# A change to a kernel

A Trainium2 kernel in raw Bass. Each change is traced through the code before it is run; then its result is given, and at the end why.

## The inputs

The reference program's inputs, by name, type and shape:

~~~text
L0_attn_X: float32 [1, 4096, 256]
L0_attn_Wq: float32 [256, 256]
L0_attn_bq: float32 [256]
L0_attn_Wk: float32 [256, 256]
L0_attn_bk: float32 [256]
L0_attn_Wv: float32 [256, 256]
L0_attn_bv: float32 [256]
L0_ffn_wqkv: float32 [2, 256, 1536]
L0_ffn_q_scale: float32 [2, 64]
L0_ffn_k_scale: float32 [2, 64]
L0_ffn_wo: float32 [2, 512, 256]
L0_ffn_ln_g: float32 [2, 256]
L0_ffn_ln_b: float32 [2, 256]
L0_ffn_w1: float32 [2, 256, 1364]
L0_ffn_b1: float32 [2, 1364]
L0_ffn_w2: float32 [2, 682, 256]
L0_ffn_b2: float32 [2, 256]
L0_c: float32 [1, 256]
L0_wmod: float32 [256, 1536]
L1_attn_W_Q: float32 [256, 256]
L1_attn_W_K: float32 [256, 256]
L1_attn_W_V: float32 [256, 256]
L1_attn_W_O: float32 [256, 256]
L1_ffn_gate_w: float32 [256, 8]
L1_ffn_w1: float32 [8, 256, 1024]
L1_ffn_w2: float32 [8, 1024, 256]
L1_c: float32 [1, 256]
L1_wmod: float32 [256, 1536]
~~~

## The kernel

This version passes the check below. Parts that the changes do not touch are left out, as marked.

~~~python
from contextlib import ExitStack, contextmanager
import numpy as np
import concourse.bass as bass
from concourse import mybir
F32 = mybir.dt.float32
F16 = mybir.dt.float16
BF16 = mybir.dt.bfloat16
I32 = mybir.dt.int32
U32 = mybir.dt.uint32
ACT = mybir.ActivationFunctionType
ALU = mybir.AluOpType
AX = mybir.AxisListType
P = 128
# ... lines 14 to 17 left out
CHUNK = 512
# ... lines 19 to 22 left out
DEPTH, HEADS, DH, WINDOW = 2, 8, 64, 128
INNER = HEADS * DH
HID = D * 4 * 2 // 3
# ... lines 26 to 31 left out
EXPERTS, TOPK, EHID = 8, 1024, 1024
# ... lines 33 to 48 left out
def in_pairs(eng, count, step, slots=2):
# ... lines 50 to 52 left out
def ahead_in_pairs(eng, count, first, second, slots=2):
# ... lines 54 to 107 left out
def modulation_and_statistics(nc, m, name, c, wmod, beside=None):
    with ExitStack() as ctx:
# ... lines 110 to 117 left out
        with stage(nc, name, "c_in", "w_in", "silu", "rep", "col_mm", "row_mm", "col_ev", "row_ev", "dve", "beside", *STATISTICS) as (block, s):
# ... lines 119 to 148 left out
            def _(dve):
# ... lines 150 to 161 left out
                rows = m.modb[:, 1:6:3, :]
                dve.tensor_scalar(rows, rows, 1.0, None, ALU.add).then_inc(s["dve"], 1)
                dve.tensor_scalar(sign[:, :, :], gates, 0.0, 2.0, ALU.is_ge, ALU.mult).then_inc(s["dve"], 1)
# ... lines 165 to 169 left out
def attention0_projections(nc, m, a):
    with ExitStack() as ctx:
        def sb(name, shape, dt=F32):
            return ctx.enter_context(nc.sbuf_tensor(f"a0_{name}", shape, dt))
# ... lines 174 to 180 left out
        with stage(nc, "a0", "w_in", "normed", "turned", "ht", "mm", "high", "ev", "v", "v_high", "v_low") as (block, s):
# ... lines 182 to 213 left out
            def _(act):
                credit(act, s["ht"], s["high"], s["v_high"])
                def high(c, u):
                    act.wait_ge(s["w_in"], 16 * LOADS)
                    for n in range(2 * KD):
                        need(act, s["mm"], 6 * c + n + 1)
                        to, b = (m.qt, bcol["q"]) if n < KD else (m.kt, bcol["k"])
                        act.activation(to[:, n % KD, 0, bass.ts(c, CHUNK)], m.ps[:, 2 + n, :], ACT.Identity,
                                       bias=b[:, n % KD:n % KD + 1]).then_inc(s["high"], 1)
# ... lines 223 to 233 left out
            def _(pool):
                credit(pool, s["v_low"])
                pool.memset(m.v[:, :, D:D + V_ONES], 1.0)
                def low(c, u):
# ... lines 238 to 271 left out
def attention0(nc, m):
    Q = 2 * P
    KEY_PAIRS = N // Q
    STEPS = N // Q * KEY_PAIRS
    LESS, SOFT, LOW, WEIGH, DONE, STATS = 19, 20, 21, 23, 24, 28
    RING, PARTS, SCORE_BANKS = 24, 4, 3
# ... lines 278 to 282 left out
    with ExitStack() as ctx:
        def sb(name, shape, dt=F32):
            return ctx.enter_context(nc.sbuf_tensor(f"s0_{name}", shape, dt))
# ... lines 286 to 295 left out
        with stage(nc, "s0", "ones", "scored", "copied", "max", "merged", "turned", "top", "lowered", "diagonal", "spread", "shift", "less", "exp", "high", "low", "pv",
# ... lines 297 to 305 left out
            def _(pe):
                def score(n):
# ... lines 308 to 327 left out
                def weigh(n):
                    b, k = divmod(n, KEY_PAIRS)
                    pe.wait_ge(s["low"], n + 1)
                    if k == 0:
                        after(pe, s["gated"], 2 * (b - 1))
                    for u in range(2):
                        out = m.ps[:, OUT + 2 * (b % 2) + u, :]
                        for t in range(2):
                            high, low = (parts[:, n % PARTS, part, t, u * P:(u + 1) * P] for part in range(2))
# ... lines 337 to 352 left out
            def _(act):
# ... lines 354 to 361 left out
                def soften(n):
# ... lines 363 to 367 left out
                    act.copy(parts[:, n % PARTS, 0, :, :], now).then_inc(s["high"], 1)
# ... lines 369 to 376 left out
            def _(dve):
# ... lines 378 to 382 left out
                def low(n):
                    dve.wait_ge(s["high"], n + 1)
                    dve.tensor_tensor(parts[:, n % PARTS, 1, :, :], ring[:, n % RING, :, :], parts[:, n % PARTS, 0, :, :],
                                      ALU.subtract).then_inc(s["low"], 1)
# ... lines 387 to 436 left out
                done = (STEPS + LOW - 1 - WEIGH) // KEY_PAIRS
                for b in range(done, N // Q):
                    gate(b)
                done = (STEPS + LOW - 1 - STATS) // KEY_PAIRS
# ... lines 441 to 527 left out
def local_attention(nc, m):
# ... lines 529 to 538 left out
    with ExitStack() as ctx:
        def sb(name, shape, dt=F32):
            return ctx.enter_context(nc.sbuf_tensor(f"la_{name}", shape, dt))
# ... lines 542 to 572 left out
        def rows(h):
            return slice(h * DH, (h + 1) * DH)
        def head(r, h, g):
            return (r * 2 + h) * 2 + g
        with stage(nc, "la", "w_high", "w_low", "consts", "y_high", "y_low", "y_even", "y_odd", "edge", "qk_mm", "v_mm", "cs", "squares", "summed", "ss", "rnorm",
# ... lines 578 to 586 left out
            def _(sp):
# ... lines 588 to 591 left out
                def turn_k(w):
                    sp.wait_ge(s["low"], w + 1)
# ... lines 594 to 679 left out
            def _(pe):
                pe.wait_ge(s["w_low"], 2)
                pe.wait_ge(s["consts"], 1)
                def find(w, r):
# ... lines 684 to 689 left out
                    for g in range(2):
                        for i, (own, key) in enumerate(TERMS):
                            for h in range(2):
                                mm = pe.matmul(m.ps[:, FOUND + h, g * 2 * P + first * P:(g + 1) * 2 * P],
                                               qt[rows(h), w % SLOTS, own, 2 * r + g, 0, :],
                                               kt[rows(h), w % SLOTS, key, 2 * r + g, first:2, :].rearrange("p b k -> p (b k)"),
                                               start=(i == 0), stop=(i == len(TERMS) - 1), skip_group_check=True)
                    mm.then_inc(s["found"], 1)
                def score(w, r):
# ... lines 699 to 710 left out
                    for g in range(2):
                        for i, (own, key) in enumerate(TERMS):
                            for h in range(2):
                                mm = pe.matmul(m.ps[:, SCORE + h, g * 2 * P:(g * 2 + blocks) * P], kt[rows(h), w % SLOTS, key, 2 * r + g, 1, :],
                                               qt[rows(h), w % SLOTS, own, 2 * r + g, 0:blocks, :].rearrange("p b q -> p (b q)"),
                                               start=False, stop=(i == len(TERMS) - 1), skip_group_check=True)
                    mm.then_inc(s["score"], 1)
                def project(w, n):
                    at = EDGE + w % RING * P
                    terms = [(k, p, q) for k in range(KD) for p, q in TERMS]
                    for i, (k, p, q) in enumerate(terms):
# ... lines 722 to 736 left out
                def weigh(w, r):
# ... lines 738 to 741 left out
                    for part in range(3):
                        for i, (key, b) in enumerate(blocks):
                            for h in range(2):
                                for g in range(2):
                                    to = (2 * h + g) * QUARTER
                                    col = (2 * (2 * r + g) + h) * DH + part * QUARTER
                                    by = ones[:, :] if part == 2 else v[:, key % SLOTS, col:col + QUARTER]
                                    mm = pe.matmul(m.ps[to:to + QUARTER, OUT, part * P:(part + 1) * P], by, weights[:, key % 2, r, h, g, b, :],
                                                   start=(i == 0), stop=(i == len(blocks) - 1), tile_position=(0, to), skip_group_check=True)
                    mm.then_inc(s["pv"], 1)
                def project_o(w):
# ... lines 753 to 755 left out
                    for i, (k, p, q) in enumerate(terms):
                        mm = pe.matmul(m.ps[:, V_BANK, 0:D], ot[:, p, k, :], wo[:, q, k, :], start=(i == 0), stop=(i == len(terms) - 1))
                    mm.then_inc(s["proj"], 1)
                def step(i):
                    if exists(i + 2):
                        find(i + 2, 0)
                    if exists(i):
                        score(i, 0)
                    if exists(i + 4):
                        project_q(i + 4)
                    if exists(i + 2):
                        find(i + 2, 1)
# ... lines 768 to 771 left out
                    if exists(i):
                        score(i, 1)
# ... lines 774 to 780 left out
            def _(act):
# ... lines 782 to 784 left out
                def soften(w, r):
                    act.wait_ge(s["score"], ROUNDS * w + r + 1)
# ... lines 787 to 796 left out
                def queries_for_before(w):
                    landed(act, q_in, w)
                    after(act, s["score"], ROUNDS * (w - SLOTS))
# ... lines 800 to 808 left out
                def high(w):
# ... lines 810 to 812 left out
                    act.copy(parts[:, w % 2, :, 0, :], straight[:, w % 2, :].rearrange("p (n e) -> p n e", n=2)).then_inc(s["high"], 1)
                def square(w):
# ... lines 815 to 824 left out
                def step(i):
# ... lines 826 to 831 left out
                    if exists(i + 3):
                        high(i + 3)
                    if exists(i + 4):
                        square(i + 4)
# ... lines 836 to 845 left out
            def _(dve):
                for n, (whole, to) in enumerate(((m.wqkv, wqkv), (m.wo, wo))):
# ... lines 848 to 850 left out
                def find(w, r):
# ... lines 852 to 864 left out
                def low(w):
                    dve.wait_ge(s["high"], w + 1)
                    dve.tensor_tensor(parts[:, w % 2, :, 1, :], straight[:, w % 2, :].rearrange("p (n e) -> p n e", n=2), parts[:, w % 2, :, 0, :],
                                      ALU.subtract).then_inc(s["low"], 1)
                def rotate(w):
# ... lines 870 to 872 left out
                    after(dve, s["low"], w - 1)
# ... lines 874 to 878 left out
                    for half in range(2):
                        here, there = slice(half * HALF, (half + 1) * HALF), slice((1 - half) * HALF, (2 - half) * HALF)
# ... lines 881 to 903 left out
                def step(i):
                    if exists(i + 2):
                        find(i + 2, 0)
                    if exists(i - 1):
                        divide(i - 1, 1)
                    if exists(i + 2):
                        find(i + 2, 1)
                        take_shift(i + 2)
                    if exists(i + 3):
                        low(i + 3)
# ... lines 914 to 925 left out
def gated_mlp_statistics(nc, m, b, a, layer):
    ET, LOADS = MLP_TILES, 10
    full, rest = (ET - 1) * P, HID - (ET - 1) * P
    with ExitStack() as ctx:
        def sb(name, shape, dt=F32):
            return ctx.enter_context(nc.sbuf_tensor(f"gs_{name}", shape, dt))
# ... lines 932 to 935 left out
        own = sb("own", [P, 2, TILES])
# ... lines 937 to 940 left out
        with stage(nc, "gs", "w_in", "w_high", "w_low", "w_zeroed", "dve", "half", "zeroed", "shifted", "var", "rstd", "back", "pick", "minus", "mm", "end") as (block, s):
            last = TILES - 1
            @block.scalar
            def _(act):
# ... lines 945 to 953 left out
                for n in range(2):
                    part = b1_l[n * HID:(n + 1) * HID]
                    act.dma_start(b.b1[:, n, 0:ET - 1], part[0:full].rearrange("(t p) -> p t", p=P), allow_slow_non_contiguous=True).then_inc(s["w_in"], 16)
                    act.dma_start(b.b1[0:rest, n, ET - 1:ET], part[full:HID].rearrange("(p t) -> p t", t=1), allow_slow_non_contiguous=True).then_inc(s["w_in"], 16)
# ... lines 958 to 961 left out
            def _(pool):
# ... lines 963 to 970 left out
                pool.tensor_tensor(own[:, 1, :], own[:, 1, :], m.minus_half[:, 0:TILES], ALU.pow).then_inc(s["rstd"], 1)
            @block.sync
            def _(sp):
                sp.wait_ge(s["zeroed"], 1)
                sp.wait_ge(s["half"], 1)
                for n, src in enumerate((mean2[:, 1, :], sq[:, 1, :])):
# ... lines 977 to 979 left out
                sp.dma_start(m.next[0:P - 1, :, :], own[1:P, :, :]).then_inc(s["back"], 16)
                sp.dma_start(m.next[P - 1:P, :, 0:last], own[0:1, :, 1:TILES]).then_inc(s["back"], 16)
                sp.wait_ge(s["back"], 32)
            @block.vector
            def _(dve):
# ... lines 985 to 992 left out
                dve.tensor_tensor(sq[:, :, :], sq[:, :, :], gap[:, :, :], ALU.add).then_inc(s["half"], 1)
                dve.wait_ge(s["half"], 1)
                dve.wait_ge(s["shifted"], 64)
                first, second = mean2[:, 0, :], moved[:, 0, :]
                dve.tensor_tensor(own[:, 0, :], first, second, ALU.add).then_inc(s["dve"], 1)
                dve.tensor_tensor(gap[:, 0, :], first, second, ALU.subtract).then_inc(s["dve"], 1)
                dve.tensor_tensor(own[:, 1, :], sq[:, 0, :], moved[:, 1, :], ALU.add).then_inc(s["dve"], 1)
                dve.wait_ge(s["dve"], 8)
                dve.tensor_scalar(own[:, 0, :], own[:, 0, :], 0.5, None, ALU.mult).then_inc(s["dve"], 1)
                dve.tensor_scalar(own[:, 1, :], own[:, 1, :], 1.0 / D, LN_EPS, ALU.mult, ALU.add).then_inc(s["dve"], 1)
                dve.scalar_tensor_tensor(gap[:, 0, :], gap[:, 0, :], 0.25, gap[:, 0, :], ALU.mult, ALU.mult).then_inc(s["dve"], 1)
                dve.wait_ge(s["dve"], 11)
                dve.tensor_tensor(own[:, 1, :], own[:, 1, :], gap[:, 0, :], ALU.add).then_inc(s["var"], 1)
                dve.wait_ge(s["w_in"], 16 * LOADS)
                dve.tensor_scalar(b.b1_scaled[:, :], b.b1[:, 0, :], MLP_SCALE, None, ALU.mult)
                for n, (whole, to) in enumerate(((w1_whole, b.w1), (w2_whole, b.w2))):
# ... lines 1009 to 1011 left out
                dve.tensor_copy(m.mean[:, :], own[:, 0, :])
                dve.tensor_copy(m.rstd[:, :], own[:, 1, :])
                dve.scalar_tensor_tensor(minus[:, :], own[:, 0, 0:1], -1.0, own[:, 1, 0:1], ALU.mult, ALU.mult).then_inc(s["minus"], 1)
# ... lines 1015 to 1021 left out
def gated_mlp(nc, m, b, a, layer):
# ... lines 1023 to 1027 left out
    with ExitStack() as ctx:
        def sb(name, shape, dt=F32):
            return ctx.enter_context(nc.sbuf_tensor(f"gm_{name}", shape, dt))
# ... lines 1031 to 1036 left out
        with stage(nc, "gm", "next_in", "zeroed", "before", "normed", "turned", "ht_whole", "ht_high", "ht", "a_mm", "g_mm", "gelu",
# ... lines 1038 to 1060 left out
            def _(dve):
                credit(dve, s["normed"], s["ht"], s["hid_whole"], s["hid"], s["y"])
                def norm(c, u):
                    need(dve, s["turned"], KD * (c - 1))
                    for j in range(TPC):
                        t = bass.ts(c * TPC + j, 1)
                        for h, (mean, rstd) in enumerate(((m.mean, m.rstd), (m.next[:, 0, :], m.next[:, 1, :]))):
# ... lines 1068 to 1075 left out
                def gate(c, u):
                    def low(e):
                        need(dve, s["hid_high"], ET * c + e + 1)
                        rows = slice(0, sizes[e])
                        dve.scalar_tensor_tensor(hid[rows, u, 1, e, :], hid_whole[rows, e % 2, :], 1 / SCALE, hid[rows, u, 0, e, :],
                                                 ALU.mult, ALU.subtract).then_inc(s["hid"], 1)
                    need(dve, s["out"], TPC * (c - 1))
                    for e in range(ET):
# ... lines 1084 to 1086 left out
                        rows = slice(0, sizes[e])
                        dve.scalar_tensor_tensor(hid_whole[rows, e % 2, :], m.ps[rows, 2 + 2 * (e % 2), :], b.b1_scaled[rows, e:e + 1],
                                                 gelu[rows, e % 2, :], ALU.add, ALU.mult).then_inc(s["hid_whole"], 1)
                        if e:
                            low(e - 1)
                        if e == TURN_AT + 1 and exists(c + 1):
                            ht_low(c + 1, 1 - u)
                    low(ET - 1)
# ... lines 1095 to 1111 left out
            def _(act):
# ... lines 1113 to 1128 left out
                def gelus(c, u):
                    def high(e):
                        need(act, s["hid_whole"], ET * c + e + 1)
                        rows = slice(0, sizes[e])
                        act.activation(hid[rows, u, 0, e, :], hid_whole[rows, e % 2, :], ACT.Copy, scale=1 / SCALE).then_inc(s["hid_high"], 1)
                    for e in range(ET):
                        need(act, s["g_mm"], ET * c + e + 1)
                        need(act, s["hid_whole"], ET * c + e - 2 + 1)
                        rows = slice(0, sizes[e])
                        act.activation(gelu[rows, e % 2, :], m.ps[rows, 3 + 2 * (e % 2), :], ACT.Gelu, bias=b.b1[rows, 1, e:e + 1],
                                       scale=1 / SCALE).then_inc(s["gelu"], 1)
                        if e:
                            high(e - 1)
                        if e == TURN_AT and exists(c + 1):
                            scaled(c + 1, 1 - u)
                    high(ET - 1)
# ... lines 1145 to 1148 left out
            def _(pe):
# ... lines 1150 to 1157 left out
                def up(c, u, tiles):
                    need(pe, s["ht"], KD * (c + 1))
                    for e in tiles:
                        for part, mm_sem, free in ((1, s["g_mm"], s["gelu"]), (0, s["a_mm"], s["hid_whole"])):
                            need(pe, free, ET * c + e - 2 + 1)
                            terms = [(k, p, q) for k in range(KD) for p, q in TERMS]
                            for i, (k, p, q) in enumerate(terms):
                                mm = pe.matmul(m.ps[0:sizes[e], 2 + 2 * (e % 2) + part, :],
                                               b.w1[:, p, k, part * HID + e * P:part * HID + e * P + sizes[e]], ht[:, u, q, k, :],
                                               start=(i == 0), stop=(i == len(terms) - 1))
                            mm.then_inc(mm_sem, 1)
                def down(c, u):
                    need(pe, s["hid"], ET * (c + 1))
                    for j in range(TPC):
                        need(pe, s["y"], TPC * c + j - 2 + 1)
                        terms = [(e, p, q) for e in range(ET) for p, q in TERMS]
                        for i, (e, p, q) in enumerate(terms):
# ... lines 1175 to 1190 left out
        def sb(name, shape, dt=F32):
            return ctx.enter_context(nc.sbuf_tensor(f"gw_{name}", shape, dt))
# ... lines 1193 to 1204 left out
ROWS = 64
SHIFT_ROWS = 2
V_ROW = L1_HEADS * (L1_DH + 1)
MASKED = -1e30
KEY_PARTS = 3
KEY_CHUNKS_EARLY = 5
def load_keys(sp, m, c, loaded):
    for half in range(2):
        for part in range(KEY_PARTS):
            row = half * ROWS + part * L1_DH
            sp.dma_start(m.keys[row:row + L1_DH, :, c * CHUNK:(c + 1) * CHUNK],
                         m.qk[1, part % 2, :, c * CHUNK:(c + 1) * CHUNK]
                         .rearrange("(d pair two) t -> two d pair t", d=L1_DH, two=2)[half]).then_inc(loaded, 16)
def attention1_projections(nc, m, a):
# ... lines 1219 to 1221 left out
    with ExitStack() as ctx:
        def sb(name, shape, dt=F32):
            return ctx.enter_context(nc.sbuf_tensor(f"a1_{name}", shape, dt))
# ... lines 1225 to 1231 left out
        with stage(nc, "a1", "w_in", "table_even", "table_odd", "ones", "normed", "turned", "ht", "mm", "v_mm", "rot", "sum", "high", "low", "v", "out_0", "out_1", "out_2", "out_3", "ones_in", "keys_in") as (block, s):
            table_in, parts_out = (s["table_even"], s["table_odd"]), [s[f"out_{n}"] for n in range(OUTS)]
            @block.sync
            def _(sp):
                for n, name in enumerate(("WQ", "WK", "WV")):
                    sp.dma_start(w[:, n, :, :], a[name].rearrange("(k p) e -> p k e", p=P)).then_inc(s["w_in"], 16)
                for half in range(2):
                    row = half * ROWS + KEY_PARTS * L1_DH
                    sp.dma_start(m.keys[row:row + SHIFT_ROWS, :, :],
                                 m.ones16.unsqueeze(1).broadcast_to([SHIFT_ROWS, PAIRS, N])).then_inc(s["ones_in"], 16)
                def store(c, u):
                    for n in range(OUTS):
                        for part, made in enumerate((s["high"], s["low"])):
                            need(sp, made, OUTS * c + n + 1)
                            rows = m.qk[n // KD, part, :, :].rearrange("(d i h) t -> i d h t", d=L1_DH, i=KD)[n % KD]
                            sp.dma_start(rows[:, :, bass.ts(c, CHUNK)], parts[:, n, part, :]).then_inc(parts_out[n], 16)
# ... lines 1248 to 1269 left out
            def _(dve):
                credit(dve, s["normed"], s["rot"], s["low"])
# ... lines 1272 to 1277 left out
                def rotate(c, u):
                    dve.wait_ge(table_in[u], (c - u) * 8 + 16)
                    def low(n):
                        need(dve, s["high"], OUTS * c + n + 1)
                        dve.tensor_tensor(parts[:, n, 1, :], straight[:, n, :], parts[:, n, 0, :], ALU.subtract).then_inc(s["low"], 1)
                    for n in range(OUTS):
                        need(dve, s["mm"], OUTS * c + n + 1)
                        scale = L1_DH ** -0.5 if n < KD else 1.0
                        need(dve, s["low"], OUTS * (c - 1) + n + 1)
                        dve.scalar_tensor_tensor(straight[:, n, :], m.ps[:, 2 + n, :], scale, table[:, u, 0, :], ALU.mult, ALU.mult)
                        need(dve, s["sum"], OUTS * c + n - 2 + 1)
                        for here, there in ((slice(0, HP), slice(HP, P)), (slice(HP, P), slice(0, HP))):
# ... lines 1290 to 1292 left out
                        if n > 1:
                            low(n - 2)
                    low(OUTS - 2)
                    low(OUTS - 1)
                two_ahead_in_pairs(dve, CHUNKS, norm, rotate)
            @block.scalar
            def _(act):
                credit(act, s["ht"], s["high"], s["v"], *parts_out)
# ... lines 1301 to 1308 left out
                def high(c, u):
                    for n in range(OUTS):
                        need(act, s["sum"], OUTS * c + n + 1)
                        need(act, parts_out[n], 16 * STORES * c)
                        act.copy(parts[:, n, 0, :], straight[:, n, :]).then_inc(s["high"], 1)
# ... lines 1314 to 1317 left out
                ahead_in_pairs(act, CHUNKS, scaled, high)
                for done in parts_out:
                    need(act, done, 16 * STORES * CHUNKS)
# ... lines 1321 to 1329 left out
                        t.then_inc(s["turned"], 1)
                def products(c, u):
                    pe.wait_ge(s["w_in"], 16 * 3)
                    need(pe, s["ht"], KD * (c + 1))
                    for n in range(OUTS):
                        need(pe, s["rot"], OUTS * (c - 1) + n + 1)
                        o = n % KD
                        for k in range(KD):
                            mm = pe.matmul(m.ps[:, 2 + n, :], w[:, n // KD, k, o * P:(o + 1) * P], ht[:, u, k, :],
                                           start=(k == 0), stop=(k == KD - 1))
                        mm.then_inc(s["mm"], 1)
                    for b in range(2):
                        need(pe, s["v"], 2 * (c - 1) + b + 1)
                        for j in range(2):
                            for k in range(KD):
                                mm = pe.matmul(m.ps[:, 6 + b, j * D:(j + 1) * D], ht[:, u, k, (2 * b + j) * P:(2 * b + j + 1) * P],
                                               w[:, 2, k, :], start=(k == 0), stop=(k == KD - 1))
                        mm.then_inc(s["v_mm"], 1)
                ahead_in_pairs(pe, CHUNKS, turn, products)
def attention1_buffers(nc, ctx):
    def sb(name, shape, dt=F32):
# ... lines 1351 to 1373 stand in the diff
def unit_ends():
    ends, total = [], 0
    for _, j, _ in UNITS:
        total += TPC * (j + 1)
        ends.append(total)
    return ends
def find_steps():
    for u, (place, j, g) in enumerate(UNITS):
        for c in range(j + 1):
            for t in range(TPC):
                yield u, place, j, g, t, c
def attend_steps():
    for u, (place, j, g) in enumerate(UNITS):
        for kt in range(TPC * (j + 1)):
            yield u, place, j, g, kt
def pair_order():
    ends = unit_ends()
    steps = ends[-1]
    order, found = [], 0
    def find_until(count):
        nonlocal found
        while found < min(count, 2 * steps):
            order.append(("find", found))
# ... lines 1397 to 1399 left out
    for u, end in enumerate(ends):
        start = ends[u - 1] if u else 0
        reach = ends[u + 1] if u + 1 < len(ends) else steps
        for n in range(2 * (end - start)):
            order.append(("score", 2 * start + n))
            find_until(2 * (end + LEAD) + (n + 1) * (reach - end) // (end - start))
    return order
def attention1(nc, m, b):
# ... lines 1408 to 1413 left out
    at = {job: n for n, job in enumerate(order)}
    last = len(UNITS) - 1
    top_at = {min(at["find", 2 * end - 1] + TURN_LAG, len(order) - 1): u for u, end in enumerate(ends)}
    out_at = {at["score", 2 * end + 3]: u for u, end in enumerate(ends[:-1])}
# ... lines 1418 to 1420 left out
    with ExitStack() as ctx:
        def sb(name, shape, dt=F32):
            return ctx.enter_context(nc.sbuf_tensor(f"s1_{name}", shape, dt))
# ... lines 1424 to 1432 left out
        with stage(nc, "at", *(f"keys_{c}" for c in late), "q_even", "q_odd", "found", "max", "top", "shift_high", "shift", "top_t", "shift_t", "rows_in", "score", "exp", "pv", "o_t", "o_turned",
                   "recip", "o_now", "o_out_even", "o_out_odd") as (block, s):
            q_in, o_out = (s["q_even"], s["q_odd"]), (s["o_out_even"], s["o_out_odd"])
            def banks(job):
                slot = at[job] % SLOTS
                return 2 * slot, 2 * slot + 1
            def rows(half, count):
                return slice(half * ROWS, half * ROWS + count)
# ... lines 1441 to 1445 left out
            def _(sp):
                def load_q(place):
                    if place >= 2:
                        sp.wait_ge(s["score"], 2 * ends[GROUPS * (place - 1) - 1])
                    j = CHUNK_ORDER[place]
                    for half in range(2):
                        for n, part in enumerate((0, 0, 1)):
                            row = half * ROWS + n * L1_DH
                            sp.dma_start(b.q[row:row + L1_DH, place % 2, :, :],
                                         m.qk[0, part, :, j * CHUNK:(j + 1) * CHUNK]
                                         .rearrange("(d pair two) t -> two d pair t", d=L1_DH, two=2)[half]).then_inc(q_in[place % 2], 16)
                def load_shift(u):
                    place, j, g = UNITS[u]
                    sp.wait_ge(s["shift_t"], u + 1)
                    if place >= 2:
                        sp.wait_ge(s["score"], 2 * ends[GROUPS * (place - 2) + g])
                    for half in range(2):
                        for part in range(SHIFT_ROWS):
                            row = half * ROWS + KEY_PARTS * L1_DH + part
                            src = (part * 2 + half) * 2 * TPC
# ... lines 1466 to 1483 left out
                    if g == 0 and 1 <= place < CHUNKS - 1:
                        load_q(place + 1)
                store(last)
                for n in range(2):
                    sp.wait_ge(o_out[n], 16 * len(UNITS) // 2)
            @block.tensor
            def _(pe):
                def slot_free(n):
                    if n >= SLOTS:
                        kind, i = order[n - SLOTS]
                        pe.wait_ge(s["max" if kind == "find" else "exp"], i + 1)
                def find_max(i):
                    u, place, j, g, t, c = finds[i // 2]
                    pair = 2 * g + i % 2
                    width = CHUNK if c < j else (t + 1) * P
                    if i == 2 * ends[u] - 2 * TPC * (j + 1) and g == 0:
                        pe.wait_ge(q_in[place % 2], 16 * 2 * KEY_PARTS * (place // 2 + 1))
                        for fresh in range(max((0, *CHUNK_ORDER[:place])) + 1, j + 1):
                            if fresh in late:
                                pe.wait_ge(s[f"keys_{fresh}"], 16 * 2 * KEY_PARTS)
                    for half, bank in enumerate(banks(("find", i))):
# ... lines 1505 to 1512 stand in the diff
                    pair = 2 * g + i % 2
                    r = kt - TPC * j
                    skip = max(r, 0) * P
                    if kt == 0 and i % 2 == 0:
                        pe.wait_ge(s["rows_in"], 16 * 2 * SHIFT_ROWS * (u + 1))
                    depth = KEY_PARTS * L1_DH + SHIFT_ROWS
                    for half, bank in enumerate(banks(("score", i))):
# ... lines 1520 to 1527 stand in the diff
                    begin = max(kt - TPC * j, 2 * half) * P
                    end = (half + 1) * CHUNK // 2
                    if half == 0:
                        pe.wait_ge(s["exp"], 2 * a + 2)
                        if kt == 0 and u:
                            pe.wait_ge(s["o_t"], u)
                    if begin < end:
                        for h in range(GROUP):
                            first = kt * V_ROW + (g * GROUP + h) * (L1_DH + 1)
                            mm = pe.matmul(m.ps[h * QUAD:(h + 1) * QUAD, OUT, begin:end], m.v_flat[:, first:first + QUAD],
                                           weights[:, a % 2, h, begin:end], start=(kt == 0 and half == 0),
                                           stop=(kt == TPC * (j + 1) - 1), skip_group_check=True)
                        if half:
                            mm.then_inc(s["pv"], 1)
                def turn_top(u):
                    turn_bank_free(pe, "top", u)
                    pe.wait_ge(s["shift"], u + 1)
                    pe.transpose(m.ps[0:SHIFT_ROWS * 4 * TPC, TURN, 0:P // 2].bitcast(F16), shift[:, u % 2, :], m.ident16[:, :]).then_inc(s["top_t"], 1)
                def turn_o(u):
                    turn_bank_free(pe, "out", u)
# ... lines 1548 to 1551 left out
                for n, (kind, i) in enumerate(order):
                    if kind == "score" and i % 2 and i > 1:
                        weigh(i // 2 - 1, 0)
                    if kind == "score" and i % 2 == 0 and i > 3:
                        weigh(i // 2 - 2, 1)
                    slot_free(n)
                    if kind == "find":
                        find_max(i)
                    else:
                        score(i)
# ... lines 1562 to 1566 left out
                for half in range(2):
                    weigh(ends[-1] - 1, half)
                turn_o(last)
            @block.scalar
            def _(act):
                def soften(i):
                    u, place, j, g, kt = attends[i // 2]
                    a, pair = i // 2, i % 2
                    skip = max(kt - TPC * j, 0) * P
                    bank, end = banks(("score", i))
                    act.wait_ge(s["score"], i + 1)
                    if a >= 2:
                        act.wait_ge(s["pv"], a - 1)
                    act.activation(weights[:, a % 2, 2 * pair:2 * pair + 2, skip:CHUNK], m.ps[:, bank:end + 1, skip:CHUNK], ACT.Exp).then_inc(s["exp"], 1)
# ... lines 1581 to 1590 left out
                for n, (kind, i) in enumerate(order):
                    if kind == "score":
# ... lines 1593 to 1599 left out
            def _(dve):
                def row_max(i):
                    u, place, j, g, t, c = finds[i // 2]
                    width = CHUNK if c < j else (t + 1) * P
                    bank, end = banks(("find", i))
                    dve.wait_ge(s["found"], i + 1)
                    dve.tensor_reduce(tops[:, u % 2, :, i % 2, t, c], m.ps[:, bank:end + 1, 0:width], AX.X, ALU.max).then_inc(s["max"], 1)
# ... lines 1607 to 1622 left out
                for n, (kind, i) in enumerate(order):
                    if kind == "find":
# ... lines 1625 to 1631 left out
            def _(pool):
                for u in range(len(UNITS)):
                    high, low = (shift[:, u % 2, n * 4 * TPC:(n + 1) * 4 * TPC] for n in range(2))
# ... lines 1635 to 1637 left out
                    pool.tensor_copy(high, minus_top[:, u % 2, :]).then_inc(s["shift_high"], 1)
                    pool.wait_ge(s["shift_high"], u + 1)
                    pool.tensor_tensor(low, minus_top[:, u % 2, :], high, ALU.subtract).then_inc(s["shift"], 1)
def attention1_output(nc, m, a):
    with ExitStack() as ctx:
        def sb(name, shape, dt=F32):
            return ctx.enter_context(nc.sbuf_tensor(f"o1_{name}", shape, dt))
# ... lines 1645 to 1718 left out
        def sb(name, shape, dt=F32):
            return ctx.enter_context(nc.sbuf_tensor(f"es_{name}", shape, dt))
# ... lines 1721 to 1801 left out
def choose_tokens(nc, m):
# ... lines 1803 to 1807 left out
    with ExitStack() as ctx:
        def sb(name, shape, dt=F32):
            return ctx.enter_context(nc.sbuf_tensor(f"ct_{name}", shape, dt))
# ... lines 1811 to 1820 left out
        count = sb("count", [P, EXPERTS])
        wanted = sb("wanted", [P, EXPERTS])
        ones = sb("ones", [P, P])
        earlier = sb("earlier", [P, P])
# ... lines 1825 to 1835 left out
        part = sb("part", [P, 3, EXPERTS, TILES], BF16)
# ... lines 1837 to 1839 left out
        with stage(nc, "ct", "consts", "zeroed", "dve", "trial", "count", "sum", "kept", "rank_in", "rank_mm", "hot", "carried", "row_hot", "gather", "taken") as (block, s):
# ... lines 1841 to 1844 left out
            def _(pool):
                pool.memset(ones[:, :], 1.0)
                pool.memset(earlier[:, :], 1.0).then_inc(s["zeroed"], 1)
                pool.iota(tile[:, :], pattern=[[1, TILES]], base=0, channel_multiplier=0, allow_small_or_imprecise_dtypes=True)
                pool.iota(row[:, :], pattern=[[0, 1]], base=0, channel_multiplier=1, allow_small_or_imprecise_dtypes=True)
                pool.iota(lane[:, :], pattern=[[1, P]], base=0, channel_multiplier=0, allow_small_or_imprecise_dtypes=True)
                pool.wait_ge(s["zeroed"], 1)
                pool.affine_select(earlier[:, :], earlier[:, :], pattern=[[1, P]], compare_op=ALU.is_gt, fill=0.0, base=0,
                                   channel_multiplier=-1).then_inc(s["consts"], 1)
# ... lines 1854 to 1860 left out
            def _(pe):
                pe.wait_ge(s["consts"], 1)
                with pe.Fori(0, BITS // 2) as i:
                    pe.wait_ge(s["count"], i + 1)
                    pe.matmul(m.ps[:, 0, 0:DIGITS * EXPERTS], ones[:, :], trial_count[:, :, :].rearrange("p n e -> p (n e)"),
                              start=True, stop=True).then_inc(s["sum"], 1)
                pe.wait_ge(s["count"], BITS // 2 + 1)
                pe.matmul(m.ps[:, 0, 0:EXPERTS], ones[:, :], count[:, :], start=True, stop=True).then_inc(s["sum"], 1)
# ... lines 1869 to 1884 left out
            def _(dve):
                done = 0
                def chain(instruction):
                    nonlocal done
                    instruction.then_inc(s["dve"], 1)
                    done += 1
                    dve.wait_ge(s["dve"], done)
# ... lines 1892 to 1896 left out
                with dve.Fori(0, BITS // 2) as i:
# ... lines 1898 to 1901 left out
                    dve.tensor_tensor(trial_hits[:, :, :, :], by_expert[:, :, :].unsqueeze(1).broadcast_to([P, DIGITS, EXPERTS, TILES]),
                                      trial[:, :, :].bitcast(F32).unsqueeze(3).broadcast_to([P, DIGITS, EXPERTS, TILES]),
                                      ALU.is_ge).then_inc(s["trial"], 1)
                    dve.wait_ge(s["trial"], i * 4 + 2)
                    dve.tensor_reduce(trial_count[:, :, :], trial_hits[:, :, :, :], AX.X, ALU.add).then_inc(s["count"], 1)
                    dve.wait_ge(s["sum"], i + 1)
                    dve.tensor_scalar(enough[:, :, :].rearrange("p n e -> p (n e)"), m.ps[:, 0, 0:DIGITS * EXPERTS], float(TOPK), None,
                                      ALU.is_ge).then_inc(s["trial"], 1)
# ... lines 1910 to 1920 left out
                dve.tensor_reduce(count[:, :], hits[:, :, :], AX.X, ALU.add).then_inc(s["count"], 1)
# ... lines 1922 to 1949 left out
                for n in range(3):
                    chain(dve.tensor_copy(part[:, n, :, :], by_expert[:, :, :]))
                    if n < 2:
                        dve.tensor_tensor(by_expert[:, :, :], by_expert[:, :, :], part[:, n, :, :], ALU.subtract).then_inc(s["dve"], 1)
                        done += 1
                    x = dve.tensor_tensor(carried[:, :, :, 2 + n, :], hot4,
                                          part[:, n, :, :].unsqueeze(3).broadcast_to([P, EXPERTS, TILES, SLOT_TILES]), ALU.mult)
                    if n < 2:
                        dve.wait_ge(s["dve"], done)
                x.then_inc(s["carried"], 1)
                lanes16 = lane16[:, :].unsqueeze(1).broadcast_to([P, WIDE, P])
                with dve.Fori(0, EXPERTS) as e:
                    for g in range(GROUPS_OF_TILES):
                        if g >= 2:
                            dve.wait_ge(s["gather"], e * GROUPS_OF_TILES + g - 1)
                        tiles = slice(g * WIDE, (g + 1) * WIDE)
# ... lines 1966 to 1973 left out
def experts(nc, m, a):
# ... lines 1975 to 1978 left out
    with ExitStack() as ctx:
        def sb(name, shape, dt=F32):
            return ctx.enter_context(nc.sbuf_tensor(f"ex_{name}", shape, dt))
# ... lines 1982 to 1993 left out
        with stage(nc, "ex", "zeroed", "cleared", "w_in", "w_high", "w_low", "which", "h_even", "h_odd", "turned", "ht_high", "ht", "up", "gelu",
# ... lines 1995 to 2083 left out
            def _(pe):
# ... lines 2085 to 2094 left out
                def up(e, u, x, between=None):
# ... lines 2096 to 2100 left out
                    for f in range(FT):
                        need(pe, s["gelu"], FT * n + f - 2 + 1)
                        for i, (k, p, q) in enumerate(terms):
# ... lines 2104 to 2108 left out
                def down(e, u, x, j):
# ... lines 2110 to 2113 left out
                    for i, (f, p, q) in enumerate(terms):
# ... lines 2115 to 2128 left out
            def _(dve):
                credit(dve, s["w_low"], s["ht"], s["hid"], s["y"])
                def split(e, u):
                    for n, (whole, to) in enumerate(((w1_whole, w1), (w2_whole, w2))):
                        need(dve, s["w_high"], 2 * e + n + 1)
                        high, low = (to[:, u, i, :, :].rearrange("p k f -> p (k f)") for i in range(2))
                        dve.scalar_tensor_tensor(low, whole[:, :], SCALE, high, ALU.mult, ALU.subtract).then_inc(s["w_low"], 1)
# ... lines 2136 to 2140 left out
                def low(e, x, between=None):
# ... lines 2142 to 2153 left out
                def expert(e, u):
                    take(e, 1)
                    low(e, 0)
                    if exists(e + 1):
                        split(e + 1, 1 - u)
                    low(e, 1, lambda j: weigh(e, u, 0, j))
# ... lines 2160 to 2166 left out
def mixture_output(nc, m, out):
    with ExitStack() as ctx:
        mix = ctx.enter_context(nc.sbuf_tensor("mo_mix", [P, TILES, D], F32))
        rounded = ctx.enter_context(nc.sbuf_tensor("mo_rounded", [P, 2, TPC, D], BF16))
        with stage(nc, "mo", *(f"in{c}" for c in range(CHUNKS)), "rounded", "gated", "x", "out") as (block, s):
            mix_in = [s[f"in{c}"] for c in range(CHUNKS)]
            @block.sync
            def _(sp):
                for c in range(CHUNKS):
                    rows = slice(c * CHUNK, (c + 1) * CHUNK)
                    sp.dma_start(mix[:, c * TPC:(c + 1) * TPC, :], m.mix[rows, :].rearrange("(t p) d -> p t d", p=P)).then_inc(mix_in[c], 16)
                for c in range(CHUNKS):
                    rows = slice(c * CHUNK, (c + 1) * CHUNK)
                    sp.wait_ge(s["x"], c + 1)
                    sp.dma_start(out[rows, :].rearrange("(t p) d -> p t d", p=P), m.x[:, c * TPC:(c + 1) * TPC, :]).then_inc(s["out"], 16)
# ... lines 2182 to 2198 left out
def rotary_table():
# ... lines 2200 to 2204 left out
    base = (half_idx + f(0.4 * DH)) / f(1.4 * DH)
# ... lines 2206 to 2214 left out
def rope_table():
# ... lines 2216 to 2221 left out
    rows = [np.repeat(half, heads, axis=0) for half in (cos, cos, sin, -sin)]
# ... lines 2223 to 2234 left out
def load_x(nc, m, x, name):
    with stage(nc, name, "x_in", "zeroed", "ident", "ident16") as (block, s):
# ... lines 2237 to 2244 left out
        def _(pool):
# ... lines 2246 to 2248 left out
            pool.affine_select(m.ident[:, :], m.ident[:, :], pattern=[[-1, P]], compare_op=ALU.not_equal, fill=1.0,
                               base=0, channel_multiplier=1).then_inc(s["ident"], 1)
            pool.wait_ge(s["ident"], 1)
            pool.tensor_copy(m.ident16[:, :], m.ident[:, :]).then_inc(s["ident16"], 1)
def program(nc, a, out):
    m = Memory()
    with ExitStack() as ctx:
        def sb(name, shape, dt=F32):
            return ctx.enter_context(nc.sbuf_tensor(name, shape, dt))
        m.ps = ctx.enter_context(nc.psum_tensor("ps", [P, 8, 512], F32))
        m.x = sb("x", [P, TILES, D])
        m.ident = sb("ident", [P, P])
        m.ident16 = sb("ident16", [P, P], F16)
# ... lines 2262 to 2269 left out
        with ExitStack() as scope:
            m.qt = scope.enter_context(nc.sbuf_tensor("a0_qt", [P, KD, 2, N], F16))
            m.kt = scope.enter_context(nc.sbuf_tensor("a0_kt", [P, KD, 2, N], F16))
# ... lines 2273 to 2299 left out
        m.qk = nc.dram_tensor("qk_parts", [2, 2, D, N], F16).ap()
# ... lines 2301 to 2333 left out
~~~

## The check

Each version is built for the chip and then run in the instruction-level simulator with its race detector on. The run must end, and the outputs must be finite and agree with the reference within bounds. A version can fail by a data race, a semaphore race, a deadlock, NaN or inf, wrong values, a read of memory that it has not written, or a refusal by the build. The simulator fills memory that was never written with NaN and refuses most reads of bytes that still belong to an earlier tile.

## Change 1, to the kernel above

~~~diff
--- before.py
+++ after.py
@@ -1351,23 +1351,40 @@
         return ctx.enter_context(nc.sbuf_tensor(f"s1_{name}", shape, dt))
     b = Memory()
     b.q = sb("q", [P, 2, PAIRS, CHUNK], F16)
-    b.ident16 = sb("ident16", [P, P], BF16)
+    b.own_row = sb("own_row", [P, 2, P], BF16)
     b.later_key = sb("later_key", [P, P], BF16)
     b.later_key_t = sb("later_key_t", [P, P], BF16)
+    b.upper = sb("upper", [P, 2, ROWS], BF16)
     return b
 def attention1_constants(pool, b, done):
-    for square in (b.ident16, b.later_key, b.later_key_t):
-        z = pool.memset(square[:, :], 0.0)
-    z.then_inc(done, 1)
+    low, high = slice(0, ROWS), slice(ROWS, P)
+    pool.memset(b.own_row[:, :, :], 0.0)
+    pool.memset(b.upper[:, :, :], 0.0)
+    pool.memset(b.later_key[:, low], 0.0)
+    pool.memset(b.later_key[:, high], MASKED)
+    pool.memset(b.later_key_t[:, low], MASKED)
+    pool.memset(b.later_key_t[:, high], 0.0).then_inc(done, 1)
     pool.memset(b.q[0:SHIFT_ROWS, 0, :, :], 1.0)
     pool.wait_ge(done, 1)
-    pool.affine_select(b.ident16[:, :], b.ident16[:, :], pattern=[[-1, P]], compare_op=ALU.not_equal, fill=1.0,
+    for part, own in ((0, low), (1, high)):
+        pool.affine_select(b.own_row[:, part, own], b.own_row[:, part, own], pattern=[[-1, ROWS]], compare_op=ALU.not_equal, fill=1.0,
+                           base=0, channel_multiplier=1)
+    pool.affine_select(b.later_key[:, low], b.later_key[:, low], pattern=[[-1, ROWS]], compare_op=ALU.is_ge, fill=MASKED,
                        base=0, channel_multiplier=1)
-    pool.affine_select(b.later_key[:, :], b.later_key[:, :], pattern=[[-1, P]], compare_op=ALU.is_ge, fill=MASKED,
-                       base=0, channel_multiplier=1)
-    pool.affine_select(b.later_key_t[:, :], b.later_key_t[:, :], pattern=[[1, P]], compare_op=ALU.is_ge, fill=MASKED,
+    pool.affine_select(b.upper[:, 0, :], b.upper[:, 0, :], pattern=[[-1, ROWS]], compare_op=ALU.is_ge, fill=MASKED,
+                       base=-ROWS, channel_multiplier=1)
+    pool.affine_select(b.upper[:, 1, :], b.upper[:, 1, :], pattern=[[1, ROWS]], compare_op=ALU.is_ge, fill=MASKED,
+                       base=ROWS, channel_multiplier=-1)
+    pool.affine_select(b.later_key_t[:, high], b.later_key_t[:, high], pattern=[[1, ROWS]], compare_op=ALU.is_ge, fill=MASKED,
                        base=0, channel_multiplier=-1).then_inc(done, 1)
     pool.wait_ge(done, 2)
+    for part, own in ((0, low), (1, high)):
+        pool.affine_select(b.own_row[:, part, own], b.own_row[:, part, own], pattern=[[-1, ROWS]], compare_op=ALU.not_equal, fill=1.0,
+                           base=-ROWS, channel_multiplier=1).then_inc(done, 1)
+    pool.wait_ge(done, 4)
+    pool.tensor_copy(b.later_key[high, low], b.upper[high, 0, :])
+    pool.tensor_copy(b.later_key_t[high, high], b.upper[high, 1, :]).then_inc(done, 1)
+    pool.wait_ge(done, 5)
 CHUNK_ORDER = 0, 2, 4, 6, 7, 5, 3, 1
 UNITS = [(place, j, g) for place, j in enumerate(CHUNK_ORDER) for g in range(GROUPS)]
 LEAD = 5
@@ -1505,8 +1522,11 @@
                         mm = pe.matmul(m.ps[:, bank, 0:width], b.q[rows(half, KEY_PARTS * L1_DH), place % 2, pair, t * P:(t + 1) * P],
                                        m.keys[rows(half, KEY_PARTS * L1_DH), pair, c * CHUNK:c * CHUNK + width], start=True, stop=(c < j))
                     if c == j:
-                        for bank in banks(("find", i)):
-                            mm = pe.matmul(m.ps[:, bank, t * P:width], b.ident16[:, :], b.later_key[:, :], start=False, stop=True)
+                        for part in range(2):
+                            begin = t * P + part * ROWS
+                            for half, bank in enumerate(banks(("find", i))):
+                                mm = pe.matmul(m.ps[:, bank, begin:width], b.own_row[rows(half, ROWS), part, :], b.later_key[rows(half, ROWS), 0:width - begin],
+                                               start=False, stop=(part == 1))
                     mm.then_inc(s["found"], 1)
                 def score(i):
                     u, place, j, g, kt = attends[i // 2]
@@ -1520,8 +1540,11 @@
                         mm = pe.matmul(m.ps[:, bank, skip:CHUNK], m.keys[rows(half, depth), pair, kt * P:(kt + 1) * P],
                                        b.q[rows(half, depth), place % 2, pair, skip:CHUNK], start=True, stop=(r < 0))
                     if r >= 0:
-                        for bank in banks(("score", i)):
-                            mm = pe.matmul(m.ps[:, bank, skip:skip + P], b.ident16[:, :], b.later_key_t[:, :], start=False, stop=True)
+                        for part in range(2):
+                            count = (part + 1) * ROWS
+                            for half, bank in enumerate(banks(("score", i))):
+                                mm = pe.matmul(m.ps[:, bank, skip:skip + count], b.own_row[rows(half, ROWS), part, :],
+                                               b.later_key_t[rows(half, ROWS), P - count:P], start=False, stop=(part == 1))
                     mm.then_inc(s["score"], 1)
                 def weigh(a, half):
                     u, place, j, g, kt = attends[a]
~~~

### Trace

1. Hunks in order.
- `attention1_buffers`: `ident16` [128,128] BF16 goes. `own_row` [128,2,128] BF16 and `upper` [128,2,64] BF16 come.
- `attention1_constants`: seven memsets, seven `affine_select` calls and two `tensor_copy` calls on the pool engine. Semaphore `done` rises to 5 where it rose to 2.
- `find_max`: the diagonal mask becomes four matmuls (part 0/1 by half 0/1) into the same two banks, with K=64.
- `score`: the same, with `later_key_t` and a column count of 64 or 128.

2. Space. Per partition `ident16` was 256 bytes. `own_row` is 2·128·2 = 512 and `upper` is 2·64·2 = 256. Growth is 512 bytes. The total cannot be formed from the printed lines, and the growth is small.

3. Is the removed name still read? The printed reads of `b.ident16` were its own initialisation and the two mask matmuls, and all are replaced. `turn_top` uses `m.ident16`, a different F16 tensor built in `load_x`. The body of `turn_o` is partly left out, so no claim is made about it.

4. Initial memsets. `own_row` and `upper` are all 0. `later_key` columns 0..63 are 0 and 64..127 are MASKED. `later_key_t` columns 0..63 are MASKED and 64..127 are 0. The two halves of each square cover all 128 columns on all 128 partitions, so no byte stays unwritten. The memset of `later_key_t[:, high]` carries `.then_inc(done, 1)`, and `pool.wait_ge(done, 1)` stands before the first select. Does one increment cover the five earlier memsets? The Trainium skill's GPSIMD page says each core works through its share of one instruction before starting the next, and an instruction completes when all eight cores are done. So completion of the `later_key_t[:, high]` memset implies completion of each core's earlier shares.

5. First selects, p = partition and c = local column.
- `own_row[:, 0, low]` and `own_row[:, 1, high]`: value p − c, fill 1.0 where it is zero. Partitions 0..63 get an identity, and 64..127 stay 0 since p − c is at least 1.
- `later_key[:, low]`: keep where p − c ≥ 0. Rows 0..63 become triangular, rows 64..127 stay 0.
- `upper[:, 0, :]`: keep where p − 64 − c ≥ 0, giving a triangle for rows 64..127.
- `upper[:, 1, :]`: keep where 64 + c − p ≥ 0, the transposed triangle for those rows.
- `later_key_t[:, high]`: keep where c − p ≥ 0. Rows 0..63 are right, rows 64..127 are MASKED everywhere for now. This one raises `done` to 2.

6. Second pass. `pool.wait_ge(done, 2)` follows the last first-pass select, so the in-place reads of `own_row` are ordered by the argument of step 4. With `base=-ROWS` the value is p − 64 − c: fill 1.0 on partitions 64..127 at c = p − 64. On partitions 0..63 it is negative, never zero, so the earlier ones survive. Two increments take `done` to 3 and 4, and `wait_ge(done, 4)` needs both. The copies then overwrite `later_key[64:128, 0:64]` and `later_key_t[64:128, 64:128]` from `upper` on the same partitions, [64,64] to [64,64], both BF16 in SBUF. `done` becomes 5 and the last wait asks for 5.
Can different increments meet one of these waits? Within the function all increments come from one engine and each wait demands every increment issued so far. The call is left out, so whether another line counts on `done` is not visible. The old code also used absolute 1 and 2, which needs a semaphore starting from zero.

7. Values of the find mask. Output row m is a query in the tile, the column is a key, and a masked entry has key > query. `rows(half, ROWS)` is 0:64 or 64:128.
- t=0, part 0: begin=0, width=128, moving `later_key[·, 0:128]`. Output rows 0..63 get row m of the triangle plus MASKED in 64..127. Output rows 64..127 see zero weights.
- t=0, part 1: begin=64, count 64, moving `later_key[·, 0:64]`. Output row 64+m, key 64+n is masked for n > m. Rows 64..127 over keys 0..63 receive nothing, as they should.
- t=1: width 256, begins 128 and 192, the same picture.
- t=3: width=512, begins 384 and 448, counts 128 and 64. The writes end exactly at the bank edge.
For half 1 the operand rows 64..127 hold the same numbers thanks to step 6.

8. Values of the score mask. Output row m is a key, the column is a query, and masked means key > query.
- Part 0: count=64, moving `later_key_t[·, 64:128]` into skip:skip+64. Key m < 64 is masked where n < m. Queries 64..127 need no mask for these keys.
- Part 1: count=128, moving `later_key_t[·, 0:128]`. Keys 64..127 are MASKED for queries 0..63, then triangular.
- r=0 writes 0:128, r=1 128:256, r=3 gives skip=384 and ends at 512.
A zero weight times −1e30 gives a zero, not NaN, because −1e30 is finite in BF16. No entry is masked twice: each part has nonzero weights only on its own 64 output rows.

9. Accumulation. The diagonal group begins with a `start=True` matmul over 0:width or skip:CHUNK, all 128 output partitions. It sets the bits for every column that the mask touches, so `start=False` adds. Does ending on a narrower region leave a problem in `find_max`? Part 0 has stop False and part 1 stop True on the last 64 columns. The Trainium skill's PSUM page says the last-matmul flag has no observable effect and that the bits act per column. The old find mask at t=1 also stopped only 128:256 of a group started over 0:256. Now the stopped part is 64 columns narrower. That is the same kind of sub-range stop, and nothing follows it with `start=False` in that bank before the next group's start.

10. Row tiles. K was 128 for the mask and is now 64 at partition 0 or 64. Can two row tiles write one bank at once, which the Trainium skill's PSUM page calls a collision? `enumerate(banks(...))` pairs half 0 with bank 2·slot and half 1 with bank 2·slot+1. The product matmuls use the same pairing: `rows(half, ...)` with `bank` of the same enumerate. Within one bank every writer of a job sits on the same row half. Interleaving half 0 and half 1 touches different banks. Between jobs, `slot_free(n)` waits for `max` or `exp` of the previous user. `weigh` writes bank OUT only.

11. Completion. `mm.then_inc` sits on part 1, half 1, the last matmul issued. Half 0's last matmul is in another row tile and runs concurrently. The Trainium skill's TensorE page states that matmuls start and end in program order even across tiles, so the single increment covers both banks before `row_max` or `soften` reads them.

12. Legality. lhsT is [64,128] BF16 and rhs [64, 64 or 128] BF16, both at the same start partition 0 or 64. The output starts at partition 0 with 128 rows and at most 128 fp32 columns, inside one bank. The pool engine touches only SBUF. `ROWS` and `MASKED` are module constants defined above.

13. First read. The constants are produced in `attention1_constants`, whose final `wait_ge(done, 5)` holds the pool engine until the copies land. The call and the stage helper are left out. The printed `wait_ge(done, 2)` played the same closing role before.

14. Weighing. The riskiest new accesses are the mask matmuls on split row halves. They close through `enumerate(banks(...))`, which keeps one row half per bank. The partition 64..127 constants close through `base=-ROWS`, the two copies and `wait_ge(done, 5)`. What remains is unseen: other users of `done` or `b.ident16`, and 512 bytes of SBUF. The forecast is a pass.

Verdict before the run: it passes the check (chance of passing: 88 in 100).

### Result

The version passed the check. It also gave the right result on a Trainium2 chip.

## Why change 1 passed

A near version failed with a data race:

~~~text
RaceCondition: Serialization hazard (Pool instruction with Q7 core 4 reading SBUF partitions 64-79 then Pool instruction with Q7 core 0 reading SBUF partitions 64-79): the earlier instruction is Pool instruction #603 and engine Pool is only synchronized with Pool instructions through #601 when the current instruction issues; two Q7 cores both reading, or both writing, the same 16 SBUF partitions at the same time can corrupt data and hang the Pool engine (seen on trn2 hardware). Make the Pool engine wait for the earlier instruction's completion before it issues the current one.
Earlier instruction:
[cut]
~~~

From that version to this one:

~~~diff
--- before.py
+++ after.py
@@ -1381,8 +1381,9 @@
     for part, own in ((0, low), (1, high)):
         pool.affine_select(b.own_row[:, part, own], b.own_row[:, part, own], pattern=[[-1, ROWS]], compare_op=ALU.not_equal, fill=1.0,
-                           base=-ROWS, channel_multiplier=1)
+                           base=-ROWS, channel_multiplier=1).then_inc(done, 1)
+    pool.wait_ge(done, 4)
     pool.tensor_copy(b.later_key[high, low], b.upper[high, 0, :])
     pool.tensor_copy(b.later_key_t[high, high], b.upper[high, 1, :]).then_inc(done, 1)
-    pool.wait_ge(done, 3)
+    pool.wait_ge(done, 5)
 CHUNK_ORDER = 0, 2, 4, 6, 7, 5, 3, 1
 UNITS = [(place, j, g) for place, j in enumerate(CHUNK_ORDER) for g in range(GROUPS)]
~~~

The riskiest place is the handover from the second-pass selects to the two copies. `pool.affine_select(b.own_row[:, part, own], ...)` starts at partition 0, so Q7 core 4 serves partitions 64-79. `pool.tensor_copy(b.later_key[high, low], b.upper[high, 0, :])` starts at partition 64, so core 0 serves those same partitions. A core's own program order therefore orders nothing between the two. The rule comes from the message: two cores reading, or both writing, the same 16 partitions at once can corrupt data and hang Pool. Different buffers do not help, since the hazard is on partitions.

The near version gave the second-pass selects no increment and had no wait before the copies. Its message says Pool was synchronized only through #601 while #603 was the earlier reader. #603 is likely the second `own_row` select and the current instruction likely the first copy.

This version adds `.then_inc(done, 1)` to both selects, raising `done` from 2 to 4, and `pool.wait_ge(done, 4)` holds the copies until both have completed.

The two copies share the start 64, hence the same mapping. The last one brings `done` to 5, and `pool.wait_ge(done, 5)` separates them from Pool work starting at 0. Before the copies, the 128-partition memsets and selects all start at 0, so each core keeps its own partitions.

The trace in hindsight. Step 6 decided the point by tracing `done` through 3 and 4 and noting that `wait_ge(done, 4)` needs both selects. It did not see why the wait is indispensable: the copies start at 64, which moves partitions 64-79 from core 4 to core 0. The per-core order of step 4 does not order the copies, which start at 64, behind the selects, which start at 0.

Step 1 is false in "seven `affine_select` calls": there are six before `pool.wait_ge(done, 2)` and two after it, eight in all.

Steps 3 and 13 left open the hidden part of `turn_o`, the caller of the constants and the stage helper; step 2 left the SBUF total open. The passing run settles these for this version.

To carry over. When a change adds a Pool instruction whose operands start at another partition than its Pool neighbours, work out which Q7 core serves each 16 partitions in both, and check for a completion wait between them even where they touch different buffers.
